# A change to a kernel

A Trainium2 kernel in raw Bass. Each change is traced through the code before it is run; then its result is given, and at the end why.

## The reference

~~~python
import numpy as np
import jax
import jax.numpy as jnp
def _softmax(x, axis=-1):
    return jax.nn.softmax(x, axis=axis)
def _gelu(x):
    return jax.nn.gelu(x, approximate=True)
def _silu(x):
    return jax.nn.silu(x)
def _sigmoid(x):
    return jax.nn.sigmoid(x)
def _layernorm(x, axis=-1, eps=1e-05):
    m = jnp.mean(x, axis=axis, keepdims=True)
    v = jnp.var(x, axis=axis, keepdims=True)
    return (x - m) / jnp.sqrt(v + eps)
def _scatter_add(tgt, idx, src, axis=0):
    return tgt.at[idx].add(src)
def _segment_sum(src, seg, n):
    return jax.ops.segment_sum(src, seg, n)
kernel_name = 'mk_adj_preln_d1_adj_r2_30725a'
def setup_inputs(seed: int=0):
    np.random.seed(seed)
    _w = jnp.asarray
    def _rec_inputs():
        import jax
        import jax.numpy as jnp
        _gk = jax.random.key(seed)
        x = -0.0005207 + 1.001 * jax.random.normal(jax.random.fold_in(_gk, 1), (8192, 128), jnp.float32)
        _a = jax.random.bernoulli(jax.random.fold_in(_gk, 2), 0.00195312, (8192, 8192))
        _a = jnp.logical_or(_a, jnp.swapaxes(_a, -1, -2))
        _a = jnp.logical_or(_a, jnp.eye(8192, dtype=bool))
        _af = _a.astype(jnp.float32)
        _af = _af * jax.random.uniform(jax.random.fold_in(_gk, 3), (8192, 8192), jnp.float32, 0.05, 1)
        adj = _af
        return (x, adj)
    x, adj = _rec_inputs()
    def _L0_gnn_setup():
        import jax, jax.numpy as jnp
        import numpy as np
        ALPHA = 0.1
        N, F = (8192, 128)
        key = jax.random.key(seed)
        k1, k2, k3 = jax.random.split(key, 3)
        x = jax.random.normal(k1, (N, F), dtype=jnp.float32)
        adj = jax.random.uniform(k2, (N, N), dtype=jnp.float32)
        h = jax.random.normal(k3, (N, F), dtype=jnp.float32)
        return {'x': x, 'adj': adj, 'h': h}
    _L0_gnn_all = _L0_gnn_setup()
    _L0_gnn_in = {k: v for k, v in _L0_gnn_all.items() if k in ('h',)}
    del _L0_gnn_all
    return {'x': x, 'adj': adj, 'L0_gnn_h': _L0_gnn_in['h']}
def reference(x, adj, L0_gnn_h):
    import jax
    import jax.numpy as jnp
    def _L0_gnn_ref(x, adj, h):
        import jax, jax.numpy as jnp
        import numpy as np
        ALPHA = 0.1
        N, F = (8192, 128)
        return (1.0 - ALPHA) * (adj @ x) + ALPHA * h
    h = jnp.maximum(_layernorm(x, axis=-1), 0.0)
    x = x + _L0_gnn_ref(h, adj, L0_gnn_h)
    return x
_drawn_inputs = setup_inputs
def setup_inputs(seed=0):
    import zlib
    import numpy as np
    out = dict(_drawn_inputs(seed))
    spreads = {}
    factors = {'L0_gnn_h': 3.787}
    for name, (base, spread) in spreads.items():
        noise = np.random.default_rng([zlib.crc32(name.encode()), seed]).standard_normal(out[name].shape)
        drawn = base * np.exp(spread * noise) if base else spread * noise
        out[name] = jnp.asarray(drawn.astype(out[name].dtype))
    for name, factor in factors.items():
        out[name] = (out[name] * factor).astype(out[name].dtype)
    return out
~~~

## The kernel

This version passes the check below.

~~~python
from contextlib import ExitStack
import concourse.bass as bass
from concourse import mybir
N, F = 8192, 128
P = 128
BLOCKS = N // P
CHUNK_BLOCKS = 4
COLS = CHUNK_BLOCKS * P
CHUNKS = BLOCKS // CHUNK_BLOCKS
PIECE_BLOCKS = 4
PIECES = BLOCKS // PIECE_BLOCKS
PIECE = PIECE_BLOCKS * COLS
ALPHA = 0.1
EPS = 1e-5
LOOP_CHUNKS = 3
LOOPS = (CHUNKS - 1) // LOOP_CHUNKS
LOOP_PIECES = LOOP_CHUNKS * PIECES
BANKS = 3
RAW_SLOTS, SPLIT_SLOTS = 6, 3
assert 1 + LOOPS * LOOP_CHUNKS == CHUNKS and LOOP_CHUNKS % BANKS == 0
assert LOOP_PIECES % RAW_SLOTS == 0 and LOOP_PIECES % SPLIT_SLOTS == 0
GROUP_SIZES = [4, 4, 8, 8, 16, 16, 8]
GROUPS = [(sum(GROUP_SIZES[:g]), sum(GROUP_SIZES[:g + 1])) for g in range(len(GROUP_SIZES))]
X_BEFORE_PIECE = {0: [0], 1: [1, 2], 2: [3], 3: [4], 4: [5], 5: [6]}
LOAD_H0_AT = 6
STORE_AT = 9
COPY_X_AT = 6
TRANSPOSE_AT = 8
RESIDUAL_AT = 12
FINISH_AT = 1
def build(nc, x, adj, h0, out):
    fp32, fp32r = mybir.dt.float32, mybir.dt.float32r
    ALU = mybir.AluOpType
    ACT = mybir.ActivationFunctionType
    ctx = ExitStack()
    with ctx:
        def sb(name, shape, dt=fp32):
            return ctx.enter_context(nc.sbuf_tensor(name, shape, dt))
        def ps(name, shape):
            return ctx.enter_context(nc.psum_tensor(name, shape, fp32))
        def sem(name):
            return ctx.enter_context(nc.semaphore(name))
        x_sb = sb("x_sb", [P, BLOCKS, F])
        h_hi = sb("h_hi", [P, BLOCKS, F], fp32r)
        h_lo = sb("h_lo", [P, BLOCKS, F], fp32r)
        raw = sb("raw", [P, RAW_SLOTS, PIECE])
        h0_sb = sb("h0_sb", [P, COLS])
        x_chunk = sb("x_chunk", [P, CHUNK_BLOCKS, F])
        residual = sb("residual", [P, COLS])
        finished = sb("finished", [P, COLS])
        ident = sb("ident", [P, P])
        stats = sb("stats", [P, BLOCKS, 6])
        mean_var = sb("mean_var", [P, BLOCKS, 2])
        var_eps = sb("var_eps", [P, BLOCKS])
        std = sb("std", [P, BLOCKS])
        rstd = sb("rstd", [P, BLOCKS])
        newton = sb("newton", [P, BLOCKS])
        shift = sb("shift", [P, BLOCKS])
        with nc.sbuf_tensor("h_full", [P, BLOCKS, F], fp32) as h_full:
            pass
        a_hi = sb("a_hi", [P, SPLIT_SLOTS, PIECE], fp32r)
        a_lo = sb("a_lo", [P, SPLIT_SLOTS, PIECE], fp32r)
        acc = ps("acc", [P, BANKS, COLS])
        x_t = ps("x_t", [P, COLS])
        x_landed = [sem(f"x_landed{g}") for g in range(len(GROUPS))]
        raw_landed = [sem(f"raw_landed{s}") for s in range(RAW_SLOTS)]
        h0_landed = sem("h0_landed")
        stored = sem("stored")
        ident_zero = sem("ident_zero")
        ident_ready = sem("ident_ready")
        var_ready = sem("var_ready")
        std_ready = sem("std_ready")
        scale_ready = sem("scale_ready")
        h_full_ready = sem("h_full_ready")
        h_hi_ready = sem("h_hi_ready")
        h_lo_ready = sem("h_lo_ready")
        hi_ready = sem("hi_ready")
        lo_ready = sem("lo_ready")
        piece_used = sem("piece_used")
        x_chunk_ready = sem("x_chunk_ready")
        x_t_ready = sem("x_t_ready")
        residual_ready = sem("residual_ready")
        finished_ready = sem("finished_ready")
        dve_step = sem("dve_step")
        def raw_slot(local):
            return local % RAW_SLOTS
        def raw_turn(i, local):
            return i * (LOOP_PIECES // RAW_SLOTS) + local // RAW_SLOTS
        def pieces_through(i, local):
            return i * LOOP_PIECES + (local + 1)
        def split_through(i, local):
            return i * LOOP_PIECES + (local + 1 - PIECES)
        def chunk_pieces(j):
            return [(p, j * PIECES + p) for p in range(PIECES)]
        x_v = x.rearrange("(p b) f -> p b f", b=BLOCKS)
        block = ctx.enter_context(nc.Block())
        @block.sync
        def _(sp):
            def load_piece(i, c, p, local):
                before = local - RAW_SLOTS
                if before >= PIECES:
                    sp.wait_ge(lo_ready, split_through(i, before))
                elif before >= 0:
                    sp.wait_ge(piece_used, pieces_through(i, before))
                sp.dma_start(raw[:, raw_slot(local), :],
                             adj[c, p, :, :]).then_inc(raw_landed[raw_slot(local)], 16)
            for p, local in chunk_pieces(0):
                for g in X_BEFORE_PIECE.get(p, []):
                    a, b = GROUPS[g]
                    sp.dma_start(x_sb[:, a:b, :], x_v[:, a:b, :]).then_inc(x_landed[g], 16)
                load_piece(0, 0, p, local)
                if p == LOAD_H0_AT:
                    sp.dma_start(h0_sb[:, :], h0[0, :, :]).then_inc(h0_landed, 16)
            with sp.Fori(0, LOOPS) as i:
                for j in range(1, LOOP_CHUNKS + 1):
                    c = i * LOOP_CHUNKS + j
                    for p, local in chunk_pieces(j):
                        load_piece(i, c, p, local)
                        if p == LOAD_H0_AT:
                            sp.wait_ge(residual_ready, c)
                            sp.dma_start(h0_sb[:, :], h0[c, :, :]).then_inc(h0_landed, 16)
                        if p == STORE_AT:
                            sp.wait_ge(finished_ready, c)
                            sp.dma_start(out[c - 1, :, :], finished[:, :]).then_inc(stored, 16)
            sp.wait_ge(finished_ready, CHUNKS)
            sp.dma_start(out[CHUNKS - 1, :, :], finished[:, :]).then_inc(stored, 16)
            sp.wait_ge(stored, 16 * CHUNKS)
        @block.gpsimd
        def _(pool):
            nc.gpsimd.memset(ident[:, :], 0.0).then_inc(ident_zero, 1)
            pool.wait_ge(ident_zero, 1)
            nc.gpsimd.affine_select(out=ident[:, :], in_=ident[:, :], compare_op=ALU.not_equal, fill=1.0,
                                    base=0, pattern=[[-1, P]], channel_multiplier=1).then_inc(ident_ready, 1)
        @block.scalar
        def _(act):
            def normalise(g):
                a, b = GROUPS[g]
                act.wait_ge(var_ready, g + 1)
                nc.scalar.activation(std[:, a:b], var_eps[:, a:b], ACT.Sqrt).then_inc(std_ready, 1)
                act.wait_ge(scale_ready, g + 1)
                for k in range(a, b):
                    last = nc.scalar.activation(h_full[:, k, :], x_sb[:, k, :], ACT.Relu,
                                                bias=shift[:, k:k + 1], scale=rstd[:, k:k + 1])
                last.then_inc(h_full_ready, 1)
            def high_h(g):
                a, b = GROUPS[g]
                act.wait_ge(h_full_ready, g + 1)
                nc.scalar.activation(h_hi[:, a:b, :], h_full[:, a:b, :], ACT.Copy).then_inc(h_hi_ready, 1)
            for g in range(len(GROUPS)):
                normalise(g)
                if g:
                    high_h(g - 1)
            high_h(len(GROUPS) - 1)
            nc.scalar.activation(x_chunk[:, :, :], x_sb[:, 0:CHUNK_BLOCKS, :], ACT.Copy).then_inc(x_chunk_ready, 1)
            act.wait_ge(h_lo_ready, len(GROUPS))
            with act.Fori(0, LOOPS) as i:
                for j in range(1, LOOP_CHUNKS + 1):
                    c = i * LOOP_CHUNKS + j
                    for p, local in chunk_pieces(j):
                        act.wait_ge(raw_landed[raw_slot(local)], raw_turn(i, local) * 16 + 16)
                        act.wait_ge(piece_used, pieces_through(i, local - SPLIT_SLOTS))
                        nc.scalar.activation(a_hi[:, local % SPLIT_SLOTS, :], raw[:, raw_slot(local), :],
                                             ACT.Copy).then_inc(hi_ready, 1)
                        if p == COPY_X_AT:
                            act.wait_ge(x_t_ready, c)
                            act.wait_ge(residual_ready, c)
                            nc.scalar.activation(x_chunk[:, :, :],
                                                 x_sb[:, bass.ds(c * CHUNK_BLOCKS, CHUNK_BLOCKS), :],
                                                 ACT.Copy).then_inc(x_chunk_ready, 1)
        @block.vector
        def _(dve):
            steps = [0]
            def link(instruction):
                steps[0] += 1
                instruction.then_inc(dve_step, 1)
                dve.wait_ge(dve_step, steps[0])
            def statistics(g):
                a, b = GROUPS[g]
                dve.wait_ge(x_landed[g], 16)
                for k in range(a, b):
                    last = nc.vector.bn_stats(stats[:, k, :], x_sb[:, k, :])
                link(last)
                for k in range(a, b):
                    last = nc.vector.bn_aggr(mean_var[:, k, :], stats[:, k, :])
                link(last)
                v, r, n = var_eps[:, a:b], rstd[:, a:b], newton[:, a:b]
                nc.vector.tensor_scalar(v, mean_var[:, a:b, 1], EPS, None, ALU.add).then_inc(var_ready, 1)
                dve.wait_ge(std_ready, g + 1)
                link(nc.vector.reciprocal(r, std[:, a:b]))
                link(nc.vector.tensor_tensor(n, r, r, ALU.mult))
                link(nc.vector.tensor_tensor(n, n, v, ALU.mult))
                link(nc.vector.tensor_scalar(n, n, -0.5, 1.5, ALU.mult, ALU.add))
                link(nc.vector.tensor_tensor(r, r, n, ALU.mult))
                nc.vector.scalar_tensor_tensor(out=shift[:, a:b], in0=mean_var[:, a:b, 0], scalar=-1.0,
                                               in1=r, op0=ALU.mult, op1=ALU.mult).then_inc(scale_ready, 1)
            def low_h(g):
                a, b = GROUPS[g]
                dve.wait_ge(h_hi_ready, g + 1)
                nc.vector.tensor_tensor(h_lo[:, a:b, :], h_full[:, a:b, :],
                                        h_hi[:, a:b, :].bitcast(fp32), ALU.subtract).then_inc(h_lo_ready, 1)
            def add_residual(c):
                dve.wait_ge(h0_landed, c * 16 + 16)
                dve.wait_ge(x_t_ready, c + 1)
                nc.vector.scalar_tensor_tensor(out=residual[:, :], in0=h0_sb[:, :], scalar=ALPHA, in1=x_t[:, :],
                                               op0=ALU.mult, op1=ALU.add).then_inc(residual_ready, 1)
            def finish(c, bank):
                dve.wait_ge(piece_used, c * PIECES)
                dve.wait_ge(residual_ready, c)
                nc.vector.scalar_tensor_tensor(out=finished[:, :], in0=acc[:, bank, :], scalar=1.0 - ALPHA,
                                               in1=residual[:, :], op0=ALU.mult,
                                               op1=ALU.add).then_inc(finished_ready, 1)
            for g in range(len(GROUPS)):
                statistics(g)
                if g >= 2:
                    low_h(g - 2)
            low_h(len(GROUPS) - 2)
            low_h(len(GROUPS) - 1)
            add_residual(0)
            with dve.Fori(0, LOOPS) as i:
                for j in range(1, LOOP_CHUNKS + 1):
                    c = i * LOOP_CHUNKS + j
                    for p, local in chunk_pieces(j):
                        dve.wait_ge(hi_ready, split_through(i, local))
                        dve.wait_ge(piece_used, pieces_through(i, local - SPLIT_SLOTS))
                        low = nc.vector.tensor_tensor(a_lo[:, local % SPLIT_SLOTS, :], raw[:, raw_slot(local), :],
                                                      a_hi[:, local % SPLIT_SLOTS, :].bitcast(fp32), ALU.subtract)
                        low.then_inc(lo_ready, 1)
                        if p == FINISH_AT:
                            finish(c, (j - 1) % BANKS)
                        if p == RESIDUAL_AT:
                            dve.wait_ge(finished_ready, c)
                            add_residual(c)
                            dve.wait_ge(stored, c * 16)
            finish(CHUNKS, (CHUNKS - 1) % BANKS)
        @block.tensor
        def _(pe):
            def transpose_x(c):
                pe.wait_ge(x_chunk_ready, c + 1)
                for j in range(CHUNK_BLOCKS):
                    last = nc.tensor.transpose(x_t[:, j * P:(j + 1) * P], x_chunk[:, j, :], ident[:, :])
                last.then_inc(x_t_ready, 1)
            group_of = {a // PIECE_BLOCKS: g for g, (a, _) in enumerate(GROUPS)}
            for p, local in chunk_pieces(0):
                if p in group_of:
                    pe.wait_ge(h_full_ready, group_of[p] + 1)
                pe.wait_ge(raw_landed[raw_slot(local)], 16 * raw_turn(0, local) + 16)
                for b in range(PIECE_BLOCKS):
                    k = p * PIECE_BLOCKS + b
                    last = nc.tensor.matmul(acc[:, 0, :], h_full[:, k, :],
                                            raw[:, raw_slot(local), b * COLS:(b + 1) * COLS],
                                            start=(k == 0), stop=(k == BLOCKS - 1))
                last.then_inc(piece_used, 1)
            pe.wait_ge(ident_ready, 1)
            transpose_x(0)
            pe.wait_ge(h_lo_ready, len(GROUPS))
            with pe.Fori(0, LOOPS) as i:
                for j in range(1, LOOP_CHUNKS + 1):
                    c = i * LOOP_CHUNKS + j
                    bank = acc[:, j % BANKS, :]
                    for p, local in chunk_pieces(j):
                        hi, lo = a_hi[:, local % SPLIT_SLOTS, :], a_lo[:, local % SPLIT_SLOTS, :]
                        blocks = [(p * PIECE_BLOCKS + b, slice(b * COLS, (b + 1) * COLS))
                                  for b in range(PIECE_BLOCKS)]
                        pe.wait_ge(hi_ready, split_through(i, local))
                        pe.wait_ge(lo_ready, split_through(i, local))
                        for k, cols in blocks:
                            nc.tensor.matmul(bank, h_lo[:, k, :], hi[:, cols], start=(k == 0), stop=False)
                            nc.tensor.matmul(bank, h_hi[:, k, :], hi[:, cols], start=False, stop=False)
                            last = nc.tensor.matmul(bank, h_hi[:, k, :], lo[:, cols],
                                                    start=False, stop=(k == BLOCKS - 1))
                        last.then_inc(piece_used, 1)
                        if p == TRANSPOSE_AT:
                            transpose_x(c)
def kernel(x, adj, L0_gnn_h):
    import numpy as np
    import concourse.bacc as bacc
    from concourse.bass_utils import run_bass_kernel_spmd
    x, adj, h0 = np.asarray(x), np.asarray(adj), np.asarray(L0_gnn_h)
    adj_t = np.ascontiguousarray(
        adj.reshape(P, CHUNKS, CHUNK_BLOCKS, P, PIECES, PIECE_BLOCKS).transpose(1, 4, 3, 5, 2, 0)
    ).reshape(CHUNKS, PIECES, P, PIECE)
    h0_t = np.ascontiguousarray(
        h0.reshape(P, CHUNKS, CHUNK_BLOCKS, F).transpose(1, 3, 2, 0)).reshape(CHUNKS, F, COLS)
    arrays = {"x_dram": np.ascontiguousarray(x), "adj_dram": adj_t, "h0_dram": h0_t}
    nc = bacc.Bacc("TRN2", target_bir_lowering=False, num_devices=1)
    ins = [nc.dram_tensor(name, a.shape, mybir.dt.from_np(a.dtype), kind="ExternalInput").ap()
           for name, a in arrays.items()]
    out = nc.dram_tensor("out_dram", (CHUNKS, F, COLS), mybir.dt.float32, kind="ExternalOutput").ap()
    build(nc, *ins, out)
    result = run_bass_kernel_spmd(nc, [arrays], core_ids=[0]).results[0]["out_dram"]
    return np.ascontiguousarray(
        result.reshape(CHUNKS, F, CHUNK_BLOCKS, P).transpose(3, 0, 2, 1)).reshape(N, F)
~~~

## The check

Each version is built for the chip and then run in the instruction-level simulator with its race detector on. The run must end, and the outputs must be finite and agree with the reference within bounds. A version can fail by a data race, a semaphore race, a deadlock, NaN or inf, wrong values, a read of memory that it has not written, or a refusal by the build. The simulator fills memory that was never written with NaN and refuses most reads of bytes that still belong to an earlier tile.

## Change 1, to the kernel above

~~~diff
--- before.py
+++ after.py
@@ -4,289 +4,375 @@
 N, F = 8192, 128
 P = 128
 BLOCKS = N // P
-CHUNK_BLOCKS = 4
-COLS = CHUNK_BLOCKS * P
-CHUNKS = BLOCKS // CHUNK_BLOCKS
-PIECE_BLOCKS = 4
-PIECES = BLOCKS // PIECE_BLOCKS
-PIECE = PIECE_BLOCKS * COLS
+SEG = 512
+CHUNKS = N // SEG
+QUAD = 4
+PIECE = QUAD * SEG
 ALPHA = 0.1
 EPS = 1e-5
-LOOP_CHUNKS = 3
-LOOPS = (CHUNKS - 1) // LOOP_CHUNKS
-LOOP_PIECES = LOOP_CHUNKS * PIECES
-BANKS = 3
-RAW_SLOTS, SPLIT_SLOTS = 6, 3
-assert 1 + LOOPS * LOOP_CHUNKS == CHUNKS and LOOP_CHUNKS % BANKS == 0
-assert LOOP_PIECES % RAW_SLOTS == 0 and LOOP_PIECES % SPLIT_SLOTS == 0
-GROUP_SIZES = [4, 4, 8, 8, 16, 16, 8]
+WIDE = 8
+QUADS = WIDE // QUAD
+WIDE_PIECES = BLOCKS * QUADS
+TALL_PIECES = BLOCKS // QUAD
+PIECES = WIDE_PIECES + (CHUNKS - WIDE) * TALL_PIECES
+RAW_SLOTS, SPLIT_SLOTS = 8, 3
+RING = 3
+PARTS = {0: 4, 1: 4, 2: 2, 3: 2, 4: 2, 5: 2}
+PART_SEMS = sum(PARTS.values())
+GROUP_SIZES = [1, 1, 2] + [4] * 15
 GROUPS = [(sum(GROUP_SIZES[:g]), sum(GROUP_SIZES[:g + 1])) for g in range(len(GROUP_SIZES))]
-X_BEFORE_PIECE = {0: [0], 1: [1, 2], 2: [3], 3: [4], 4: [5], 5: [6]}
-LOAD_H0_AT = 6
-STORE_AT = 9
-COPY_X_AT = 6
-TRANSPOSE_AT = 8
-RESIDUAL_AT = 12
-FINISH_AT = 1
-def build(nc, x, adj, h0, out):
-    fp32, fp32r = mybir.dt.float32, mybir.dt.float32r
+GROUP_MAX = max(GROUP_SIZES)
+FIRST_STEADY = 4
+def steady(g):
+    return GROUPS[g][0] * QUADS - 12
+LOAD_X = {0: [0, 1], 1: [2], 2: [3]}
+for _g in range(FIRST_STEADY, len(GROUPS)):
+    LOAD_X.setdefault(steady(_g) - 1, []).append(_g)
+FINISH = [(0, WIDE_PIECES), (1, WIDE_PIECES + 3)]
+for _j in range(1, CHUNKS - WIDE):
+    FINISH.append((WIDE + _j - 1, WIDE_PIECES + TALL_PIECES * _j + 1))
+    if _j + 1 < WIDE:
+        FINISH.append((_j + 1, WIDE_PIECES + TALL_PIECES * _j + 8))
+FINISH.append((CHUNKS - 1, PIECES))
+FINISH_AT = {at: n for n, (_, at) in enumerate(FINISH)}
+TURN_OF = {c: n for n, (c, _) in enumerate(FINISH)}
+WARM_UP = 9
+def parts(q):
+    n = PARTS.get(q, 1)
+    width = PIECE // n
+    return [(i, slice(i * width, (i + 1) * width)) for i in range(n)]
+def parts_through(q, part=None):
+    own = PARTS.get(q, 1) if part is None else part + 1
+    return sum(PARTS.get(k, 1) for k in range(q)) + own
+def part_of(q, seg):
+    return seg * PARTS.get(q, 1) // QUAD
+def group_of(block):
+    return next(g for g, (a, b) in enumerate(GROUPS) if a <= block < b)
+def pieces_of_chunk(c):
+    if c < WIDE:
+        return WIDE_PIECES - QUADS + c // QUAD + 1
+    return WIDE_PIECES + (c - WIDE + 1) * TALL_PIECES
+def build(nc, x, adj_wide, adj_tall, res, out):
+    fp32, fp32r, bf16 = mybir.dt.float32, mybir.dt.float32r, mybir.dt.bfloat16
     ALU = mybir.AluOpType
     ACT = mybir.ActivationFunctionType
     ctx = ExitStack()
     with ctx:
         def sb(name, shape, dt=fp32):
             return ctx.enter_context(nc.sbuf_tensor(name, shape, dt))
-        def ps(name, shape):
-            return ctx.enter_context(nc.psum_tensor(name, shape, fp32))
         def sem(name):
             return ctx.enter_context(nc.semaphore(name))
-        x_sb = sb("x_sb", [P, BLOCKS, F])
         h_hi = sb("h_hi", [P, BLOCKS, F], fp32r)
         h_lo = sb("h_lo", [P, BLOCKS, F], fp32r)
         raw = sb("raw", [P, RAW_SLOTS, PIECE])
-        h0_sb = sb("h0_sb", [P, COLS])
-        x_chunk = sb("x_chunk", [P, CHUNK_BLOCKS, F])
-        residual = sb("residual", [P, COLS])
-        finished = sb("finished", [P, COLS])
-        ident = sb("ident", [P, P])
+        a_hi = sb("a_hi", [P, SPLIT_SLOTS, PIECE], fp32r)
+        a_lo = sb("a_lo", [P, SPLIT_SLOTS, PIECE], fp32r)
+        x_sb = sb("x_sb", [P, RING, GROUP_MAX, F])
+        h_full = sb("h_full", [P, RING, GROUP_MAX, F])
+        res_sb = sb("res_sb", [P, 2, 2, SEG])
+        residual = sb("residual", [P, SEG])
+        finished = sb("finished", [P, 2, SEG])
         stats = sb("stats", [P, BLOCKS, 6])
         mean_var = sb("mean_var", [P, BLOCKS, 2])
+        minus_mean = sb("minus_mean", [P, BLOCKS])
         var_eps = sb("var_eps", [P, BLOCKS])
-        std = sb("std", [P, BLOCKS])
+        exponent = sb("exponent", [P, GROUP_MAX])
         rstd = sb("rstd", [P, BLOCKS])
-        newton = sb("newton", [P, BLOCKS])
         shift = sb("shift", [P, BLOCKS])
-        with nc.sbuf_tensor("h_full", [P, BLOCKS, F], fp32) as h_full:
-            pass
-        a_hi = sb("a_hi", [P, SPLIT_SLOTS, PIECE], fp32r)
-        a_lo = sb("a_lo", [P, SPLIT_SLOTS, PIECE], fp32r)
-        acc = ps("acc", [P, BANKS, COLS])
-        x_t = ps("x_t", [P, COLS])
+        warm = sb("warm", [P, SEG], bf16)
+        acc = ctx.enter_context(nc.psum_tensor("acc", [P, WIDE, SEG], fp32))
         x_landed = [sem(f"x_landed{g}") for g in range(len(GROUPS))]
+        part_landed = [sem(f"part_landed{i}") for i in range(PART_SEMS)]
         raw_landed = [sem(f"raw_landed{s}") for s in range(RAW_SLOTS)]
-        h0_landed = sem("h0_landed")
-        stored = sem("stored")
-        ident_zero = sem("ident_zero")
-        ident_ready = sem("ident_ready")
-        var_ready = sem("var_ready")
-        std_ready = sem("std_ready")
+        res_landed = [sem(f"res_landed{s}") for s in range(2)]
+        stored = [sem(f"stored{s}") for s in range(2)]
+        warm_ready = sem("warm_ready")
+        exponent_ready = sem("exponent_ready")
+        stats_ready = sem("stats_ready")
+        mean_var_ready = sem("mean_var_ready")
+        var_eps_ready = sem("var_eps_ready")
+        rstd_ready = sem("rstd_ready")
         scale_ready = sem("scale_ready")
         h_full_ready = sem("h_full_ready")
         h_hi_ready = sem("h_hi_ready")
         h_lo_ready = sem("h_lo_ready")
+        first_hi_ready = sem("first_hi_ready")
         hi_ready = sem("hi_ready")
         lo_ready = sem("lo_ready")
         piece_used = sem("piece_used")
-        x_chunk_ready = sem("x_chunk_ready")
-        x_t_ready = sem("x_t_ready")
         residual_ready = sem("residual_ready")
         finished_ready = sem("finished_ready")
-        dve_step = sem("dve_step")
-        def raw_slot(local):
-            return local % RAW_SLOTS
-        def raw_turn(i, local):
-            return i * (LOOP_PIECES // RAW_SLOTS) + local // RAW_SLOTS
-        def pieces_through(i, local):
-            return i * LOOP_PIECES + (local + 1)
-        def split_through(i, local):
-            return i * LOOP_PIECES + (local + 1 - PIECES)
-        def chunk_pieces(j):
-            return [(p, j * PIECES + p) for p in range(PIECES)]
-        x_v = x.rearrange("(p b) f -> p b f", b=BLOCKS)
+        def landed_turn(q):
+            return sum(1 for k in range(q % RAW_SLOTS, q + 1, RAW_SLOTS) if k not in PARTS)
         block = ctx.enter_context(nc.Block())
+        def wait_landed(engine, q, i):
+            if q in PARTS:
+                engine.wait_ge(part_landed[parts_through(q, i) - 1], 16)
+            else:
+                engine.wait_ge(raw_landed[q % RAW_SLOTS], 16 * landed_turn(q))
+        def load_piece(sp, q, i, cols):
+            source = (adj_wide[q // QUADS, q % QUADS, :, cols] if q < WIDE_PIECES else
+                      adj_tall[(q - WIDE_PIECES) // TALL_PIECES, (q - WIDE_PIECES) % TALL_PIECES, :, cols])
+            landed = part_landed[parts_through(q, i) - 1] if q in PARTS else raw_landed[q % RAW_SLOTS]
+            sp.dma_start(raw[:, q % RAW_SLOTS, cols], source).then_inc(landed, 16)
         @block.sync
         def _(sp):
-            def load_piece(i, c, p, local):
-                before = local - RAW_SLOTS
-                if before >= PIECES:
-                    sp.wait_ge(lo_ready, split_through(i, before))
-                elif before >= 0:
-                    sp.wait_ge(piece_used, pieces_through(i, before))
-                sp.dma_start(raw[:, raw_slot(local), :],
-                             adj[c, p, :, :]).then_inc(raw_landed[raw_slot(local)], 16)
-            for p, local in chunk_pieces(0):
-                for g in X_BEFORE_PIECE.get(p, []):
-                    a, b = GROUPS[g]
-                    sp.dma_start(x_sb[:, a:b, :], x_v[:, a:b, :]).then_inc(x_landed[g], 16)
-                load_piece(0, 0, p, local)
-                if p == LOAD_H0_AT:
-                    sp.dma_start(h0_sb[:, :], h0[0, :, :]).then_inc(h0_landed, 16)
-            with sp.Fori(0, LOOPS) as i:
-                for j in range(1, LOOP_CHUNKS + 1):
-                    c = i * LOOP_CHUNKS + j
-                    for p, local in chunk_pieces(j):
-                        load_piece(i, c, p, local)
-                        if p == LOAD_H0_AT:
-                            sp.wait_ge(residual_ready, c)
-                            sp.dma_start(h0_sb[:, :], h0[c, :, :]).then_inc(h0_landed, 16)
-                        if p == STORE_AT:
-                            sp.wait_ge(finished_ready, c)
-                            sp.dma_start(out[c - 1, :, :], finished[:, :]).then_inc(stored, 16)
-            sp.wait_ge(finished_ready, CHUNKS)
-            sp.dma_start(out[CHUNKS - 1, :, :], finished[:, :]).then_inc(stored, 16)
-            sp.wait_ge(stored, 16 * CHUNKS)
+            def load_x(g):
+                a, b = GROUPS[g]
+                if g >= RING:
+                    sp.wait_ge(h_full_ready, g - RING + 1)
+                sp.dma_start(x_sb[:, g % RING, 0:b - a, :], x[:, a:b, :]).then_inc(x_landed[g], 16)
+            def load_residual(n):
+                if n >= 2:
+                    sp.wait_ge(residual_ready, n - 1)
+                sp.dma_start(res_sb[:, n % 2, :, :], res[FINISH[n][0], :, :, :]).then_inc(res_landed[n % 2], 16)
+            def store(n):
+                sp.wait_ge(finished_ready, n + 1)
+                sp.dma_start(out[FINISH[n][0], :, :], finished[:, n % 2, :]).then_inc(stored[n % 2], 16)
+            for q in range(PIECES):
+                for g in LOAD_X.get(q, []):
+                    load_x(g)
+                if q >= RAW_SLOTS:
+                    sp.wait_ge(lo_ready, parts_through(q - RAW_SLOTS))
+                if q:
+                    for i, cols in parts(q):
+                        load_piece(sp, q, i, cols)
+                if q in FINISH_AT:
+                    load_residual(FINISH_AT[q])
+                if q == PIECES - 8:
+                    load_residual(len(FINISH) - 1)
+                if q - 9 in FINISH_AT:
+                    store(FINISH_AT[q - 9])
+            last = len(FINISH) - 1
+            sp.wait_ge(finished_ready, last + 1)
+            sp.dma_start(out[FINISH[last][0], :, 0:SEG // 2],
+                         finished[:, last % 2, 0:SEG // 2]).then_inc(stored[last % 2], 16)
+            sp.wait_ge(finished_ready, last + 2)
+            sp.dma_start(out[FINISH[last][0], :, SEG // 2:SEG],
+                         finished[:, last % 2, SEG // 2:SEG]).then_inc(stored[last % 2], 16)
+            sp.wait_ge(stored[(last + 1) % 2], 16 * ((last + 1) // 2))
+            sp.wait_ge(stored[last % 2], 16 * (last // 2 + 2))
         @block.gpsimd
         def _(pool):
-            nc.gpsimd.memset(ident[:, :], 0.0).then_inc(ident_zero, 1)
-            pool.wait_ge(ident_zero, 1)
-            nc.gpsimd.affine_select(out=ident[:, :], in_=ident[:, :], compare_op=ALU.not_equal, fill=1.0,
-                                    base=0, pattern=[[-1, P]], channel_multiplier=1).then_inc(ident_ready, 1)
+            nc.gpsimd.memset(warm[:, :], 0.0).then_inc(warm_ready, 1)
+            nc.gpsimd.memset(exponent[:, :], -0.5).then_inc(exponent_ready, 1)
+            pool.wait_ge(exponent_ready, 1)
+            for g, (a, b) in enumerate(GROUPS):
+                pool.wait_ge(mean_var_ready, g + 1)
+                nc.gpsimd.tensor_scalar(var_eps[:, a:b], mean_var[:, a:b, 1], EPS, None,
+                                        ALU.add).then_inc(var_eps_ready, 1)
+                nc.gpsimd.tensor_scalar(minus_mean[:, a:b], mean_var[:, a:b, 0], -1.0, None, ALU.mult)
+                pool.wait_ge(var_eps_ready, g + 1)
+                nc.gpsimd.tensor_tensor(rstd[:, a:b], var_eps[:, a:b], exponent[:, 0:b - a],
+                                        ALU.pow).then_inc(rstd_ready, 1)
+                pool.wait_ge(rstd_ready, g + 1)
+                nc.gpsimd.tensor_tensor(shift[:, a:b], minus_mean[:, a:b], rstd[:, a:b],
+                                        ALU.mult).then_inc(scale_ready, 1)
         @block.scalar
         def _(act):
-            def normalise(g):
-                a, b = GROUPS[g]
-                act.wait_ge(var_ready, g + 1)
-                nc.scalar.activation(std[:, a:b], var_eps[:, a:b], ACT.Sqrt).then_inc(std_ready, 1)
-                act.wait_ge(scale_ready, g + 1)
-                for k in range(a, b):
-                    last = nc.scalar.activation(h_full[:, k, :], x_sb[:, k, :], ACT.Relu,
-                                                bias=shift[:, k:k + 1], scale=rstd[:, k:k + 1])
-                last.then_inc(h_full_ready, 1)
+            def normalise(g, first, count):
+                a, b = GROUPS[g]
+                if first == 0:
+                    act.wait_ge(scale_ready, g + 1)
+                    if g >= RING:
+                        act.wait_ge(h_lo_ready, g - RING + 1)
+                for k in range(first, first + count):
+                    last = nc.scalar.activation(h_full[:, g % RING, k, :], x_sb[:, g % RING, k, :], ACT.Relu,
+                                                bias=shift[:, a + k:a + k + 1], scale=rstd[:, a + k:a + k + 1])
+                if first + count == b - a:
+                    last.then_inc(h_full_ready, 1)
             def high_h(g):
                 a, b = GROUPS[g]
                 act.wait_ge(h_full_ready, g + 1)
-                nc.scalar.activation(h_hi[:, a:b, :], h_full[:, a:b, :], ACT.Copy).then_inc(h_hi_ready, 1)
-            for g in range(len(GROUPS)):
-                normalise(g)
-                if g:
-                    high_h(g - 1)
-            high_h(len(GROUPS) - 1)
-            nc.scalar.activation(x_chunk[:, :, :], x_sb[:, 0:CHUNK_BLOCKS, :], ACT.Copy).then_inc(x_chunk_ready, 1)
-            act.wait_ge(h_lo_ready, len(GROUPS))
-            with act.Fori(0, LOOPS) as i:
-                for j in range(1, LOOP_CHUNKS + 1):
-                    c = i * LOOP_CHUNKS + j
-                    for p, local in chunk_pieces(j):
-                        act.wait_ge(raw_landed[raw_slot(local)], raw_turn(i, local) * 16 + 16)
-                        act.wait_ge(piece_used, pieces_through(i, local - SPLIT_SLOTS))
-                        nc.scalar.activation(a_hi[:, local % SPLIT_SLOTS, :], raw[:, raw_slot(local), :],
-                                             ACT.Copy).then_inc(hi_ready, 1)
-                        if p == COPY_X_AT:
-                            act.wait_ge(x_t_ready, c)
-                            act.wait_ge(residual_ready, c)
-                            nc.scalar.activation(x_chunk[:, :, :],
-                                                 x_sb[:, bass.ds(c * CHUNK_BLOCKS, CHUNK_BLOCKS), :],
-                                                 ACT.Copy).then_inc(x_chunk_ready, 1)
+                nc.scalar.activation(h_hi[:, a:b, :], h_full[:, g % RING, 0:b - a, :],
+                                     ACT.Copy).then_inc(h_hi_ready, 1)
+            for i, cols in parts(0):
+                load_piece(act, 0, i, cols)
+            normalise(0, 0, 1)
+            high_h(0)
+            normalise(1, 0, 1)
+            high_h(1)
+            for q in range(1, PIECES):
+                for i, cols in parts(q):
+                    wait_landed(act, q, i)
+                    if i == 0 and q >= SPLIT_SLOTS:
+                        act.wait_ge(piece_used, q - SPLIT_SLOTS + 1)
+                    nc.scalar.activation(a_hi[:, q % SPLIT_SLOTS, cols], raw[:, q % RAW_SLOTS, cols],
+                                         ACT.Copy).then_inc(hi_ready, 1)
+                if q == 1:
+                    normalise(2, 0, 2)
+                    high_h(2)
+                if q == 5:
+                    normalise(3, 0, 2)
+                if q == 6:
+                    normalise(3, 2, 2)
+                    high_h(3)
+                for g in range(FIRST_STEADY, len(GROUPS)):
+                    if q == steady(g) + 8:
+                        normalise(g, 0, 2)
+                    if q == steady(g) + 9:
+                        normalise(g, 2, 2)
+                    if q == steady(g) + 10:
+                        high_h(g)
         @block.vector
         def _(dve):
-            steps = [0]
-            def link(instruction):
-                steps[0] += 1
-                instruction.then_inc(dve_step, 1)
-                dve.wait_ge(dve_step, steps[0])
-            def statistics(g):
-                a, b = GROUPS[g]
-                dve.wait_ge(x_landed[g], 16)
-                for k in range(a, b):
-                    last = nc.vector.bn_stats(stats[:, k, :], x_sb[:, k, :])
-                link(last)
+            summed = [0]
+            def statistics(g, first, count):
+                a, b = GROUPS[g]
+                if first == 0:
+                    dve.wait_ge(x_landed[g], 16)
+                for k in range(first, first + count):
+                    last = nc.vector.bn_stats(stats[:, a + k, :], x_sb[:, g % RING, k, :])
+                if first + count == b - a:
+                    last.then_inc(stats_ready, 1)
+            def aggregate(g):
+                a, b = GROUPS[g]
+                dve.wait_ge(stats_ready, g + 1)
                 for k in range(a, b):
                     last = nc.vector.bn_aggr(mean_var[:, k, :], stats[:, k, :])
-                link(last)
-                v, r, n = var_eps[:, a:b], rstd[:, a:b], newton[:, a:b]
-                nc.vector.tensor_scalar(v, mean_var[:, a:b, 1], EPS, None, ALU.add).then_inc(var_ready, 1)
-                dve.wait_ge(std_ready, g + 1)
-                link(nc.vector.reciprocal(r, std[:, a:b]))
-                link(nc.vector.tensor_tensor(n, r, r, ALU.mult))
-                link(nc.vector.tensor_tensor(n, n, v, ALU.mult))
-                link(nc.vector.tensor_scalar(n, n, -0.5, 1.5, ALU.mult, ALU.add))
-                link(nc.vector.tensor_tensor(r, r, n, ALU.mult))
-                nc.vector.scalar_tensor_tensor(out=shift[:, a:b], in0=mean_var[:, a:b, 0], scalar=-1.0,
-                                               in1=r, op0=ALU.mult, op1=ALU.mult).then_inc(scale_ready, 1)
+                last.then_inc(mean_var_ready, 1)
             def low_h(g):
                 a, b = GROUPS[g]
                 dve.wait_ge(h_hi_ready, g + 1)
-                nc.vector.tensor_tensor(h_lo[:, a:b, :], h_full[:, a:b, :],
+                nc.vector.tensor_tensor(h_lo[:, a:b, :], h_full[:, g % RING, 0:b - a, :],
                                         h_hi[:, a:b, :].bitcast(fp32), ALU.subtract).then_inc(h_lo_ready, 1)
-            def add_residual(c):
-                dve.wait_ge(h0_landed, c * 16 + 16)
-                dve.wait_ge(x_t_ready, c + 1)
-                nc.vector.scalar_tensor_tensor(out=residual[:, :], in0=h0_sb[:, :], scalar=ALPHA, in1=x_t[:, :],
-                                               op0=ALU.mult, op1=ALU.add).then_inc(residual_ready, 1)
-            def finish(c, bank):
-                dve.wait_ge(piece_used, c * PIECES)
-                dve.wait_ge(residual_ready, c)
-                nc.vector.scalar_tensor_tensor(out=finished[:, :], in0=acc[:, bank, :], scalar=1.0 - ALPHA,
-                                               in1=residual[:, :], op0=ALU.mult,
+            def low_a(q):
+                for i, cols in parts(q):
+                    if q == 0:
+                        dve.wait_ge(first_hi_ready, i + 1)
+                    else:
+                        dve.wait_ge(hi_ready, parts_through(q, i) - PARTS[0])
+                    if i == 0 and q >= SPLIT_SLOTS:
+                        dve.wait_ge(piece_used, q - SPLIT_SLOTS + 1)
+                    nc.vector.tensor_tensor(a_lo[:, q % SPLIT_SLOTS, cols], raw[:, q % RAW_SLOTS, cols],
+                                            a_hi[:, q % SPLIT_SLOTS, cols].bitcast(fp32),
+                                            ALU.subtract).then_inc(lo_ready, 1)
+            def add_residual(n):
+                if n:
+                    dve.wait_ge(finished_ready, n)
+                dve.wait_ge(res_landed[n % 2], 16 * (n // 2 + 1))
+                nc.vector.scalar_tensor_tensor(out=residual[:, :], in0=res_sb[:, n % 2, 1, :], scalar=ALPHA,
+                                               in1=res_sb[:, n % 2, 0, :], op0=ALU.mult,
+                                               op1=ALU.add).then_inc(residual_ready, 1)
+            def finish(n, cols):
+                c = FINISH[n][0]
+                if cols.start == 0:
+                    dve.wait_ge(residual_ready, n + 1)
+                    dve.wait_ge(piece_used, pieces_of_chunk(c))
+                    if n >= 2:
+                        dve.wait_ge(stored[n % 2], 16 * (n // 2))
+                nc.vector.scalar_tensor_tensor(out=finished[:, n % 2, cols], in0=acc[:, c % WIDE, cols],
+                                               scalar=1.0 - ALPHA, in1=residual[:, cols], op0=ALU.mult,
                                                op1=ALU.add).then_inc(finished_ready, 1)
-            for g in range(len(GROUPS)):
-                statistics(g)
-                if g >= 2:
-                    low_h(g - 2)
-            low_h(len(GROUPS) - 2)
-            low_h(len(GROUPS) - 1)
-            add_residual(0)
-            with dve.Fori(0, LOOPS) as i:
-                for j in range(1, LOOP_CHUNKS + 1):
-                    c = i * LOOP_CHUNKS + j
-                    for p, local in chunk_pieces(j):
-                        dve.wait_ge(hi_ready, split_through(i, local))
-                        dve.wait_ge(piece_used, pieces_through(i, local - SPLIT_SLOTS))
-                        low = nc.vector.tensor_tensor(a_lo[:, local % SPLIT_SLOTS, :], raw[:, raw_slot(local), :],
-                                                      a_hi[:, local % SPLIT_SLOTS, :].bitcast(fp32), ALU.subtract)
-                        low.then_inc(lo_ready, 1)
-                        if p == FINISH_AT:
-                            finish(c, (j - 1) % BANKS)
-                        if p == RESIDUAL_AT:
-                            dve.wait_ge(finished_ready, c)
-                            add_residual(c)
-                            dve.wait_ge(stored, c * 16)
-            finish(CHUNKS, (CHUNKS - 1) % BANKS)
+            statistics(0, 0, 1)
+            aggregate(0)
+            statistics(1, 0, 1)
+            aggregate(1)
+            for i, cols in parts(0):
+                wait_landed(dve, 0, i)
+                nc.vector.tensor_copy(a_hi[:, 0, cols], raw[:, 0, cols]).then_inc(first_hi_ready, 1)
+            low_h(0)
+            for q in range(PIECES):
+                low_a(q)
+                if q == 0:
+                    low_h(1)
+                    statistics(2, 0, 2)
+                    aggregate(2)
+                if q == 2:
+                    low_h(2)
+                    statistics(3, 0, 2)
+                if q == 3:
+                    statistics(3, 2, 2)
+                    aggregate(3)
+                if q == 7:
+                    low_h(3)
+                for g in range(FIRST_STEADY, len(GROUPS)):
+                    at = steady(g)
+                    if at <= q < at + 4:
+                        statistics(g, q - at, 1)
+                    if q == at + 4:
+                        aggregate(g)
+                    if q == at + 11:
+                        low_h(g)
+                if q in FINISH_AT:
+                    finish(FINISH_AT[q], slice(0, SEG))
+                if q + 2 in FINISH_AT:
+                    add_residual(FINISH_AT[q + 2])
+            last = len(FINISH) - 1
+            finish(last, slice(0, SEG // 2))
+            finish(last, slice(SEG // 2, SEG))
         @block.tensor
         def _(pe):
-            def transpose_x(c):
-                pe.wait_ge(x_chunk_ready, c + 1)
-                for j in range(CHUNK_BLOCKS):
-                    last = nc.tensor.transpose(x_t[:, j * P:(j + 1) * P], x_chunk[:, j, :], ident[:, :])
-                last.then_inc(x_t_ready, 1)
-            group_of = {a // PIECE_BLOCKS: g for g, (a, _) in enumerate(GROUPS)}
-            for p, local in chunk_pieces(0):
-                if p in group_of:
-                    pe.wait_ge(h_full_ready, group_of[p] + 1)
-                pe.wait_ge(raw_landed[raw_slot(local)], 16 * raw_turn(0, local) + 16)
-                for b in range(PIECE_BLOCKS):
-                    k = p * PIECE_BLOCKS + b
-                    last = nc.tensor.matmul(acc[:, 0, :], h_full[:, k, :],
-                                            raw[:, raw_slot(local), b * COLS:(b + 1) * COLS],
-                                            start=(k == 0), stop=(k == BLOCKS - 1))
+            def wait_hi(q, i):
+                if q == 0:
+                    pe.wait_ge(first_hi_ready, i + 1)
+                else:
+                    pe.wait_ge(hi_ready, parts_through(q, i) - PARTS[0])
+            pe.wait_ge(warm_ready, 1)
+            for _ in range(WARM_UP):
+                nc.tensor.matmul(acc[:, WIDE - 1, :], warm[:, 0:P], warm[:, :], start=True, stop=True)
+            for q in range(WIDE_PIECES):
+                k, quad = q // QUADS, q % QUADS
+                slot, g = q % SPLIT_SLOTS, group_of(k)
+                if k == GROUPS[g][0] and quad == 0:
+                    pe.wait_ge(h_hi_ready, g + 1)
+                for j in range(QUAD):
+                    cols = slice(j * SEG, (j + 1) * SEG)
+                    wait_hi(q, part_of(q, j))
+                    nc.tensor.matmul(acc[:, quad * QUAD + j, :], h_hi[:, k, :], a_hi[:, slot, cols],
+                                     start=(k == 0), stop=False)
+                if k == GROUPS[g][0] and quad == 0:
+                    pe.wait_ge(h_lo_ready, g + 1)
+                for j in range(QUAD):
+                    cols = slice(j * SEG, (j + 1) * SEG)
+                    nc.tensor.matmul(acc[:, quad * QUAD + j, :], h_lo[:, k, :], a_hi[:, slot, cols],
+                                     start=False, stop=False)
+                for j in range(QUAD):
+                    cols = slice(j * SEG, (j + 1) * SEG)
+                    pe.wait_ge(lo_ready, parts_through(q, part_of(q, j)))
+                    last = nc.tensor.matmul(acc[:, quad * QUAD + j, :], h_hi[:, k, :], a_lo[:, slot, cols],
+                                            start=False, stop=(k == BLOCKS - 1))
                 last.then_inc(piece_used, 1)
-            pe.wait_ge(ident_ready, 1)
-            transpose_x(0)
-            pe.wait_ge(h_lo_ready, len(GROUPS))
-            with pe.Fori(0, LOOPS) as i:
-                for j in range(1, LOOP_CHUNKS + 1):
-                    c = i * LOOP_CHUNKS + j
-                    bank = acc[:, j % BANKS, :]
-                    for p, local in chunk_pieces(j):
-                        hi, lo = a_hi[:, local % SPLIT_SLOTS, :], a_lo[:, local % SPLIT_SLOTS, :]
-                        blocks = [(p * PIECE_BLOCKS + b, slice(b * COLS, (b + 1) * COLS))
-                                  for b in range(PIECE_BLOCKS)]
-                        pe.wait_ge(hi_ready, split_through(i, local))
-                        pe.wait_ge(lo_ready, split_through(i, local))
-                        for k, cols in blocks:
-                            nc.tensor.matmul(bank, h_lo[:, k, :], hi[:, cols], start=(k == 0), stop=False)
-                            nc.tensor.matmul(bank, h_hi[:, k, :], hi[:, cols], start=False, stop=False)
-                            last = nc.tensor.matmul(bank, h_hi[:, k, :], lo[:, cols],
-                                                    start=False, stop=(k == BLOCKS - 1))
-                        last.then_inc(piece_used, 1)
-                        if p == TRANSPOSE_AT:
-                            transpose_x(c)
+            for q in range(WIDE_PIECES, PIECES):
+                c, p = WIDE + (q - WIDE_PIECES) // TALL_PIECES, (q - WIDE_PIECES) % TALL_PIECES
+                slot, bank = q % SPLIT_SLOTS, acc[:, c % WIDE, :]
+                if p == 0:
+                    pe.wait_ge(finished_ready, TURN_OF[c % WIDE] + 1)
+                wait_hi(q, 0)
+                for b in range(QUAD):
+                    k, cols = p * QUAD + b, slice(b * SEG, (b + 1) * SEG)
+                    nc.tensor.matmul(bank, h_hi[:, k, :], a_hi[:, slot, cols], start=(k == 0), stop=False)
+                    nc.tensor.matmul(bank, h_lo[:, k, :], a_hi[:, slot, cols], start=False, stop=False)
+                pe.wait_ge(lo_ready, parts_through(q))
+                for b in range(QUAD):
+                    k, cols = p * QUAD + b, slice(b * SEG, (b + 1) * SEG)
+                    last = nc.tensor.matmul(bank, h_hi[:, k, :], a_lo[:, slot, cols], start=False,
+                                            stop=(k == BLOCKS - 1))
+                last.then_inc(piece_used, 1)
 def kernel(x, adj, L0_gnn_h):
     import numpy as np
     import concourse.bacc as bacc
     from concourse.bass_utils import run_bass_kernel_spmd
     x, adj, h0 = np.asarray(x), np.asarray(adj), np.asarray(L0_gnn_h)
-    adj_t = np.ascontiguousarray(
-        adj.reshape(P, CHUNKS, CHUNK_BLOCKS, P, PIECES, PIECE_BLOCKS).transpose(1, 4, 3, 5, 2, 0)
-    ).reshape(CHUNKS, PIECES, P, PIECE)
-    h0_t = np.ascontiguousarray(
-        h0.reshape(P, CHUNKS, CHUNK_BLOCKS, F).transpose(1, 3, 2, 0)).reshape(CHUNKS, F, COLS)
-    arrays = {"x_dram": np.ascontiguousarray(x), "adj_dram": adj_t, "h0_dram": h0_t}
+    wide = WIDE * SEG
+    adj_wide = np.ascontiguousarray(
+        adj[:wide].reshape(QUADS, QUAD, SEG, BLOCKS, P).transpose(3, 0, 4, 1, 2)
+    ).reshape(BLOCKS, QUADS, P, PIECE)
+    adj_tall = np.ascontiguousarray(
+        adj[wide:].reshape(CHUNKS - WIDE, SEG, TALL_PIECES, QUAD, P).transpose(0, 2, 4, 3, 1)
+    ).reshape(CHUNKS - WIDE, TALL_PIECES, P, PIECE)
+    x_t = x.reshape(CHUNKS, SEG, F).transpose(0, 2, 1)
+    h0_t = h0.reshape(CHUNKS, SEG, F).transpose(0, 2, 1)
+    arrays = {
+        "x_dram": np.ascontiguousarray(x.reshape(BLOCKS, P, F).transpose(1, 0, 2)),
+        "wide_dram": adj_wide,
+        "tall_dram": adj_tall,
+        "res_dram": np.ascontiguousarray(np.stack([x_t, h0_t], axis=2)),
+    }
     nc = bacc.Bacc("TRN2", target_bir_lowering=False, num_devices=1)
     ins = [nc.dram_tensor(name, a.shape, mybir.dt.from_np(a.dtype), kind="ExternalInput").ap()
            for name, a in arrays.items()]
-    out = nc.dram_tensor("out_dram", (CHUNKS, F, COLS), mybir.dt.float32, kind="ExternalOutput").ap()
+    out = nc.dram_tensor("out_dram", (CHUNKS, F, SEG), mybir.dt.float32, kind="ExternalOutput").ap()
     build(nc, *ins, out)
     result = run_bass_kernel_spmd(nc, [arrays], core_ids=[0]).results[0]["out_dram"]
-    return np.ascontiguousarray(
-        result.reshape(CHUNKS, F, CHUNK_BLOCKS, P).transpose(3, 0, 2, 1)).reshape(N, F)
+    return np.ascontiguousarray(result.reshape(CHUNKS, F, SEG).transpose(0, 2, 1)).reshape(N, F)
~~~

### Trace

1. Hunks in order.
   - Constants: 8 wide chunks in 128 pieces, 8 tall chunks in 16 pieces each, 256 pieces in all. Also `FINISH`, `LOAD_X`, `PARTS`, and 18 groups.
   - Buffers: `x_sb` and `h_full` become rings of 3, `res_sb` and `finished` have 2 slots, `raw` has 8, and `acc` takes 8 banks. `warm`, `exponent` and `minus_mean` are new.
   - Semaphores: split per part, slot and group.
   - SP: unrolled loads, residual loads and stores.
   - Pool: computes `rstd` with `ALU.pow`, and `shift`.
   - ACT: loads piece 0, normalises, writes `h_hi` and `a_hi`.
   - DVE: statistics, `a_hi` for piece 0, `a_lo`, residual and finish.
   - PE: warm-up, wide phase, tall phase. The transposes are gone.
   - Host: new layouts.

2. Space, in bytes per partition.
   - `h_hi`+`h_lo` 65536, `raw` 65536, `a_hi`+`a_lo` 49152: 180224.
   - `x_sb`+`h_full` 12288, `res_sb` 8192, `residual` 2048, `finished` 4096: 206848.
   - `stats` 1536, `mean_var` 512, four [P,64] arrays 1024, `exponent` 16, `warm` 1024: 210960.
   - The Trainium skill's SBUF page gives about 208 KiB usable. It fits by about 1,800 bytes. PSUM is exactly 8×2 KiB. Semaphores: 18+16+8+2+2 plus 17 singles = 63, under the 256 on the core, of which some are reserved.

3. Layout. `adj_wide` is [block, quads, p, quad, seg], so piece q holds contraction row `k*128+p` for chunk `quad*4+j`. `x_dram` is [p, block, f] with the same row order. Tall piece p, column block b uses k = 4p+b, matching the transpose (0,2,4,3,1). `res` index 0 is x and 1 is h0, and `add_residual` scales index 1 by ALPHA. Output [F, SEG] is transposed back. The values agree.

4. Are pieces 0 to 5 counted correctly? `parts_through(0,i)` = i+1, so `part_landed[0..3]` serve piece 0, loaded by ACT; SP skips q=0. Piece 1 takes 4..7. `hi_ready` starts with piece 1: its first part waits 5−4 = 1. Piece 2, part 1 waits 10−4 = 6: 4 from piece 1 plus 2. `lo_ready` includes piece 0. At q=6, `landed_turn` is 1. At q=8, k=0 is in PARTS and k=8 is not, giving 1. All match.

5. Raw reuse. q=8 waits `lo_ready` ≥ 4, so piece 0 has been subtracted, and its high copy is older. q=255 waits on piece 247. PE no longer reads `raw`. Each `raw_landed` slot has one DMA in flight, since the next follows a consumer of the last.

6. Split slots. ACT at q=3 overwrites `a_hi` slot 0, which DVE wrote. It waits `piece_used` ≥ 1, and piece 0 was used only after all four `lo_ready` parts, so DVE's reads are over too. `a_lo` has the same wait. For q=255 it is 253. Closed.

7. Rings. `load_x(3)` waits `h_full_ready` ≥ 1: ACT's read of group 0 is over, and statistics precede it through the scale chain. `normalise(3)` waits `h_lo_ready` ≥ 1, which implies `high_h(0)` completed. For g=17 the values are 15 and 15. Both readers of every slot are covered.

8. Pool chain. `minus_mean` carries no increment, yet `shift` reads it. Could it be stale? The `pow` issued after it increments `rstd_ready`, and `shift` waits for that. By the skill's GPSIMD page each core processes its own partitions in turn, and completion needs all eight cores, so the later `pow` completion covers `minus_mean`. `exponent` is filled and waited; `var_eps` is waited. Every Pool operand is in SBUF. Variance plus 1e-5 is positive, so the power is finite.

9. Startup progress. SP sends x0, x1; DVE aggregates both; Pool scales; ACT writes h groups 0 and 1. DVE copies piece 0, then `low_h(0)`. DVE q=0 runs `low_h(1)` and aggregates group 2, and ACT q=1 uses it. PE q=4 needs group 2's low part, from DVE q=2, which waits on no piece. PE q=8 needs group 3: ACT q=6 waits `piece_used` 4 and DVE q=7 waits 5. Nothing circles.

10. Steady groups. g=4: `steady` = 4, x loaded at SP 3 (waits `h_full_ready` 2), statistics at DVE 4..7, aggregate 8, ACT normalise 12 and 13, `high_h` 14, `low_h` 15. PE needs it at 16. g=17: `steady` = 108, done at 119, needed at 120. DVE 119 needs only `piece_used` 117.

11. Finish order. `FINISH` is (0,128), (1,131), (8,145), (2,152), (9,161), (3,168), up to (7,232), (14,241), (15,256): 16 distinct chunks and keys. PE at 128 waits `finished_ready` 1. DVE reaches that after `low_a(128)`, which waits `piece_used` 126, and the finish waits 127. Chunk 0 ends in piece 126, so 127 is correct; chunks 4 to 7 get 128. PE at 144 waits 2, at 160 waits 4, at 240 waits `TURN_OF[7]`+1 = 14.

12. Bank conflicts. At finish 0, PE may still run piece 127, on banks 4..7, while DVE reads bank 0. At finish 2 (chunk 8, bank 0) PE works in bank 1. Finish 1 (bank 1) precedes PE's piece 144. Warm-up matmuls touch bank 7, on the same in-order engine, before its `start=True` at piece 1. The PSUM page keeps different banks free of collision.

13. Residuals. `add_residual(0)` runs at DVE 126; SP loads it at 128, needing only piece 120's low part. For n=2: DVE 143, SP 145, which waits `residual_ready` 1. Before that SP stores 0 and 1 at 137 and 140, whose finishes are DVE 128 and 131. Load 15 is at SP 248 with `residual_ready` ≥ 14; DVE 254 waits `res_landed[1]` = 128, and odd loads 1..15 are eight. `residual` is rewritten only after `finished_ready` ≥ n.

14. Stores. Finish 2 at 145 needs store 0, at SP 137. Finish 14 at 241 needs store 12, at 234. Finish 15 needs `stored[1]` ≥ 112: seven odd stores. Store 14 is at SP 250. The tail waits `stored[0]` = 128 (eight stores) and `stored[1]` = 144 (seven plus two halves, a full total, so overlapping halves do not mislead it).

15. Weighing. The tightest new access is PE's reuse of banks in the tall phase, closed by `pe.wait_ge(finished_ready, TURN_OF[c % WIDE] + 1)`; next is the unsignalled `minus_mean`, closed by the `pow` wait. What remains uncertain is mainly the build's treatment of `ALU.pow` on the Pool engine, where the Trainium skill does not say. No fault is found; a pass is forecast.

Verdict before the run: it passes the check (chance of passing: 89 in 100).

### Result

The version passed the check. It also gave the right result on a Trainium2 chip.

## Why change 1 passed

A near version failed with a data race:

~~~text
RaceCondition: Single-core race (core 0)
WRITE(residual) without proper synchronization with prior op READ(residual) which is DVE instruction #291, but this WRITE is only synchronized with DVE instructions through #288.
Prior Instruction I-2326 : DVE TensorScalarPtr wait:S[piece_used]>=127 out=[dt.float32@finished_set:[[1024, 128], [1, 512]]] in=[dt.float32@acc_set:[[4096, 128], [1, 512]], 0.9, dt.float32@residual_set:[[512, 128], [1, 512]]] op0=AluOpType.mult reverse0=False op1=AluOpType.add reverse1=False apply_transpose=False is_tensor_scalar_addr=False is_scalar_tensor_tensor=True is_tensor_tensor_scan=False negate_second_output=False  update:S[finished_ready]++1
[cut]
~~~

From that version to this one:

~~~diff
--- before.py
+++ after.py
@@ -249,4 +249,6 @@
                                             ALU.subtract).then_inc(lo_ready, 1)
             def add_residual(n):
+                if n:
+                    dve.wait_ge(finished_ready, n)
                 dve.wait_ge(res_landed[n % 2], 16 * (n // 2 + 1))
                 nc.vector.scalar_tensor_tensor(out=residual[:, :], in0=res_sb[:, n % 2, 1, :], scalar=ALPHA,
~~~

The delicate place is the single-slot `residual`: `finish(0, …)` reads it and `add_residual(1)` rewrites it, both on DVE. `finish` 0 runs at q = 128. `add_residual(1)` runs at q = 129, because `FINISH` holds (1, 131) and the call tests `q + 2`.

Only `low_a(129)` lies between them, and its waits name `hi_ready` and `piece_used`, not the finish. `res_landed[1]` and the SP load behind it do not follow the finish either.

The version keeps it right with `if n: dve.wait_ge(finished_ready, n)`. Finishes 0 to n−1 give exactly n increments before `add_residual(n)`, because only the last turn increments twice and it comes after the loop.

The near version lacks those two lines. Its message names READ(residual) by DVE instruction #291, printed with `wait:S[piece_used]>=127`, 0.9 and an update of `finished_ready`: that is a `finish`. `pieces_of_chunk` gives 127 for each of chunks 0 to 3, but 290 DVE compute instructions (64 + 64 + 4 + 18 + 139 + 1) come before the first `finish`, so #291 is that of chunk 0. The WRITE was synchronised with DVE only through #288; that it is `add_residual(1)` is likely, since the writing instruction is not printed.

The deciding rule comes from the message: program order on DVE does not count as synchronisation for a write after a read. The kernel before the change had `dve.wait_ge(finished_ready, c)` ahead of `add_residual(c)`. The skill measures read-after-write on DVE; the near version on a chip is not run.

The trace in hindsight. The forecast was right. Step 13 decided it: "`residual` is rewritten only after `finished_ready` ≥ n" closes the access on which the near version failed. Step 15 leaves that access out of its riskiest ones.

Step 2 is false in "17 singles = 63": the single semaphores, `warm_ready` to `finished_ready`, number 16, so the total is 18+16+8+2+2+16 = 62, still under the 256 on the core, of which some are reserved. Its byte sum, 210960, recounts correctly.

The open doubt in step 15, `ALU.pow` on Pool, is settled: the build and simulator accept it, and the chip gave the right result. That chip run also agrees with step 8 on `minus_mean`.

To carry over. When a rewrite moves producer and consumer calls of a single-slot SBUF buffer on one DVE queue, check that each rewrite still waits, directly or through a chain of other engines' waits, on a semaphore raised by the last reader or by a later compute instruction on that queue, or follows an explicit drain, since the race detector does not take program order for that.
